# A change to a kernel

A Trainium2 kernel in Tile for eight cores. Each change is traced through the code before it is run; then its result is given, and at the end why.

## The reference

~~~python
import numpy as np
import jax
import jax.numpy as jnp
def _softmax(x, axis=-1):
    return jax.nn.softmax(x, axis=axis)
def _gelu(x):
    return jax.nn.gelu(x, approximate=True)
def _silu(x):
    return jax.nn.silu(x)
def _sigmoid(x):
    return jax.nn.sigmoid(x)
def _layernorm(x, axis=-1, eps=1e-05):
    m = jnp.mean(x, axis=axis, keepdims=True)
    v = jnp.var(x, axis=axis, keepdims=True)
    return (x - m) / jnp.sqrt(v + eps)
def _scatter_add(tgt, idx, src, axis=0):
    return tgt.at[idx].add(src)
def _segment_sum(src, seg, n):
    return jax.ops.segment_sum(src, seg, n)
kernel_name = 'mk_adaln_d1_jaxref_r8_9ac680'
def setup_float32(seed: int=0):
    np.random.seed(seed)
    _w = jnp.asarray
    def _L0_attn_setup():
        import jax, jax.numpy as jnp
        import numpy as np
        B, S, D = (1, 512, 128)
        H, W = (16, 64)
        HD = D // H
        key = jax.random.key(0)
        k1, k2, k3 = jax.random.split(key, 3)
        x = jax.random.normal(k1, (B, S, D), dtype=jnp.float32)
        w_qkv = jax.random.normal(k2, (D, 3 * D), dtype=jnp.float32) * 0.02
        w_out = jax.random.normal(k3, (D, D), dtype=jnp.float32) * 0.02
        return {'x': x, 'w_qkv': w_qkv, 'w_out': w_out}
    _L0_attn_in = _L0_attn_setup()
    def _L0_ffn_setup():
        import jax, jax.numpy as jnp
        import numpy as np
        DIM = 128
        HID = 352
        E = 8
        TOPK = 2
        B, S = (4, 128)
        key = jax.random.key(0)
        k_x, k_g, k1, k2, k3 = jax.random.split(key, 5)
        scale_d = 1.0 / np.sqrt(DIM)
        scale_h = 1.0 / np.sqrt(HID)
        return {'x': jax.random.normal(k_x, (B, S, DIM), dtype=jnp.float32), 'Wg': jax.random.normal(k_g, (E, DIM), dtype=jnp.float32) * scale_d, 'W1': jax.random.normal(k1, (E, HID, DIM), dtype=jnp.float32) * scale_d, 'W3': jax.random.normal(k3, (E, HID, DIM), dtype=jnp.float32) * scale_d, 'W2': jax.random.normal(k2, (E, DIM, HID), dtype=jnp.float32) * scale_h}
    _L0_ffn_in = _L0_ffn_setup()
    _L0_c = _w((lambda *s: np.random.randn(*s).astype(np.float32) * 0.05)(8, 128))
    _L0_wmod = _w((lambda *s: np.random.randn(*s).astype(np.float32) * 0.05)(128, 6 * 128) * 128 ** (-0.5))
    _d = {'L0_attn_x': _L0_attn_in['x'], 'L0_attn_w_qkv': _L0_attn_in['w_qkv'], 'L0_attn_w_out': _L0_attn_in['w_out'], 'L0_ffn_Wg': _L0_ffn_in['Wg'], 'L0_ffn_W1': _L0_ffn_in['W1'], 'L0_ffn_W3': _L0_ffn_in['W3'], 'L0_ffn_W2': _L0_ffn_in['W2'], 'L0_c': _L0_c, 'L0_wmod': _L0_wmod}
    _x0 = _d['L0_attn_x']
    _d['L0_attn_x'] = jax.random.normal(jax.random.fold_in(jax.random.key(0), 1), (8, 256, 128), dtype=_x0.dtype)
    del _x0
    return _d
def reference_float32(L0_attn_x, L0_attn_w_qkv, L0_attn_w_out, L0_ffn_Wg, L0_ffn_W1, L0_ffn_W3, L0_ffn_W2, L0_c, L0_wmod):
    def _L0_attn_ref(x, w_qkv, w_out):
        import jax, jax.numpy as jnp
        import numpy as np
        B, S, D = (1, 512, 128)
        H, W = (16, 64)
        HD = D // H
        b, s, d = x.shape
        qkv = x @ w_qkv
        q, k, v = jnp.split(qkv, 3, axis=-1)
        to_heads = lambda t: t.reshape(b, s, H, HD).transpose(0, 2, 1, 3)
        q, k, v = map(to_heads, (q, k, v))
        C = s // W
        qc = q.reshape(b, H, C, W, HD)
        kc = k.reshape(b, H, C, W, HD)
        vc = v.reshape(b, H, C, W, HD)
        zero = jnp.zeros_like(kc[:, :, :1])
        k_prev = jnp.concatenate([zero, kc[:, :, :-1]], axis=2)
        v_prev = jnp.concatenate([jnp.zeros_like(vc[:, :, :1]), vc[:, :, :-1]], axis=2)
        kcat = jnp.concatenate([k_prev, kc], axis=3)
        vcat = jnp.concatenate([v_prev, vc], axis=3)
        scores = jnp.einsum('bhcqd,bhckd->bhcqk', qc, kcat) / HD ** 0.5
        wq = jnp.arange(W)
        jk = jnp.arange(2 * W)
        ci = jnp.arange(C)
        causal = wq[:, None] + W >= jk[None, :]
        valid = ci[:, None, None] * W + jk[None, None, :] - W >= 0
        mask = causal[None] & valid
        scores = jnp.where(mask[None, None], scores, -jnp.inf)
        attn = jax.nn.softmax(scores, axis=-1)
        out = jnp.einsum('bhcqk,bhckd->bhcqd', attn, vcat)
        out = out.reshape(b, H, s, HD).transpose(0, 2, 1, 3).reshape(b, s, d)
        return out @ w_out
    def _L0_ffn_ref(x, Wg, W1, W3, W2):
        import jax, jax.numpy as jnp
        import numpy as np
        DIM = 128
        HID = 352
        E = 8
        TOPK = 2
        B, S = (4, 128)
        Bsz, Ssz, D = x.shape
        xt = x.reshape(Bsz * Ssz, D)
        scores = xt @ Wg.T
        top_vals, top_idx = jax.lax.top_k(scores, TOPK)
        weights = jax.nn.softmax(top_vals, axis=-1)
        h1 = jnp.einsum('td,ehd->teh', xt, W1)
        h3 = jnp.einsum('td,ehd->teh', xt, W3)
        expert_out = jnp.einsum('teh,edh->ted', jax.nn.silu(h1) * h3, W2)
        idx = top_idx[:, :, None]
        sel = jnp.take_along_axis(expert_out, idx, axis=1)
        out = jnp.sum(sel * weights[:, :, None], axis=1)
        return out.reshape(Bsz, Ssz, D)
    x = L0_attn_x
    mod = (_silu(L0_c) @ L0_wmod).reshape(L0_c.shape[0], 6, 1, -1)
    sa, ca, ga, sb, cb, gb = (mod[:, 0], mod[:, 1], mod[:, 2], mod[:, 3], mod[:, 4], mod[:, 5])
    ga = (2 * (ga >= 0) - 1) * jnp.maximum(jnp.abs(ga), 0.25)
    gb = (2 * (gb >= 0) - 1) * jnp.maximum(jnp.abs(gb), 0.25)
    h = _layernorm(x, axis=-1) * (1 + ca) + sa
    x = x + ga * _L0_attn_ref(h, L0_attn_w_qkv, L0_attn_w_out)
    h = _layernorm(x, axis=-1) * (1 + cb) + sb
    x = x + gb * _L0_ffn_ref(h, L0_ffn_Wg, L0_ffn_W1, L0_ffn_W3, L0_ffn_W2)
    return x
_drawn_inputs = setup_float32
def setup_float32(seed=0):
    import zlib
    import numpy as np
    out = dict(_drawn_inputs(seed))
    spreads = {}
    factors = {'L0_attn_w_qkv': 8.0, 'L0_attn_w_out': 8.0}
    for name, (base, spread) in spreads.items():
        noise = np.random.default_rng([zlib.crc32(name.encode()), seed]).standard_normal(out[name].shape)
        drawn = base * np.exp(spread * noise) if base else spread * noise
        out[name] = jnp.asarray(drawn.astype(out[name].dtype))
    for name, factor in factors.items():
        out[name] = (out[name] * factor).astype(out[name].dtype)
    return out
def setup_inputs():
    return {k: jnp.asarray(v).astype(jnp.bfloat16) for k, v in setup_float32(0).items()}
def reference(**inputs):
    out = reference_float32(**{k: v.astype(jnp.float32) for k, v in inputs.items()})
    return jax.tree.map(lambda v: v.astype(jnp.bfloat16), out)
~~~

## The kernel

This version passes the check below.

~~~python
import concourse.bass as bass
import concourse.tile as tile
from concourse import mybir
BF = mybir.dt.bfloat16
F32 = mybir.dt.float32
ALU = mybir.AluOpType
AF = mybir.ActivationFunctionType
ET = mybir.EngineType
SH = ("core_a", "core_b", "hbm")
NEG = -1e30
def input_shard_spec():
    return {
        "L0_attn_x": (SH, None, None),
        "L0_c": (SH, None),
        "L0_ffn_W1": (SH, None, None),
        "L0_ffn_W3": (SH, None, None),
        "L0_ffn_W2": (SH, None, None),
    }
def kernel(tc, ins, outs):
    with tc.sbuf_pool(name="sb", bufs=1) as sb, \
         tc.tile_pool(name="ps", bufs=1, space=bass.MemoryType.PSUM) as pp:
        with tc.manual_schedule(engines={ET.PE, ET.Activation, ET.DVE, ET.Pool}):
            emit(tc, sb, pp, ins, outs[0])
def emit(tc, sb, pp, ins, out_d):
    nc = tc.nc
    V, S, G, T = nc.vector, nc.scalar, nc.gpsimd, nc.tensor
    x_d, c_d, wmod_d = ins["L0_attn_x"], ins["L0_c"], ins["L0_wmod"]
    wqkv_d, wout_d, wg_d = ins["L0_attn_w_qkv"], ins["L0_attn_w_out"], ins["L0_ffn_Wg"]
    w1_d, w3_d, w2_d = ins["L0_ffn_W1"], ins["L0_ffn_W3"], ins["L0_ffn_W2"]
    GRP = [list(range(8))]
    def bank(name, dt=F32):
        n = 512 if dt == F32 else 1024
        return pp.tile([128, n], dt, name=name, tag="b", bufs=7)
    def st(shape, dt, name):
        return sb.tile(shape, dt, name=name)
    x = st([128, 2, 128], BF, "x")
    nc.sync.dma_start(out=x[:], in_=x_d[0].rearrange("(t p) d -> p t d", p=128))
    wqkv = st([128, 384], BF, "wqkv")
    nc.scalar.dma_start(out=wqkv[:], in_=wqkv_d[:, :])
    ccol = st([128, 1], BF, "ccol")
    nc.sync.dma_start(out=ccol[:], in_=c_d[:, :].rearrange("o p -> p o"))
    wmod = st([128, 768], BF, "wmod")
    nc.scalar.dma_start(out=wmod[:], in_=wmod_d[:, :])
    S.preload_act_table_set("natural_log_exp_and_others")
    zb = st([128, 256], BF, "zb")
    V.memset(zb[:], 0.0)
    junk = pp.tile([128, 512], F32, name="junk", tag="junk", bufs=1)
    def warm(n):
        for _ in range(n):
            T.matmul(junk[:, 0:256], lhsT=zb[:, 0:128], rhs=zb[:], start=True, stop=True)
    w1r = st([128, 3, 128], BF, "w1r")
    w3r = st([128, 3, 128], BF, "w3r")
    w2r = st([128, 384], BF, "w2r")
    for wr_, wd in ((w1r, w1_d), (w3r, w3_d)):
        V.memset(wr_[96:128], 0.0)
        nc.sync.dma_start(out=wr_[0:117], in_=wd[0, 0:351].rearrange("(p c) d -> p c d", c=3))
    V.memset(w2r[:, 352:384], 0.0)
    nc.sync.dma_start(out=w2r[:, 0:352], in_=w2_d[0])
    for wr_, wd in ((w1r, w1_d), (w3r, w3_d)):
        nc.sync.dma_start(out=wr_[117:118, 0, :], in_=wd[0, 351:352])
    wout = st([128, 128], BF, "wout")
    nc.sync.dma_start(out=wout[:], in_=wout_d[:, :])
    wgr = st([8, 128], BF, "wgr")
    nc.sync.dma_start(out=wgr[:], in_=wg_d[:, :])
    eps = st([128, 1], F32, "eps")
    V.memset(eps[:], 1e-5)
    ident = st([128, 128], BF, "ident")
    V.memset(ident[:], 0.0)
    G.affine_select(out=ident[:], in_=ident[:], compare_op=ALU.not_equal, fill=1.0, base=0,
                    pattern=[[-1, 128]], channel_multiplier=1)
    mk = st([128, 2, 64], BF, "mk")
    V.memset(mk[:], 0.0)
    G.affine_select(out=mk[64:128], in_=mk[64:128], compare_op=ALU.is_ge, fill=NEG, base=0,
                    pattern=[[0, 2], [1, 64]], channel_multiplier=-1)
    mk0 = st([128, 2, 64], BF, "mk0")
    G.tensor_copy(out=mk0[:], in_=mk[:])
    G.memset(mk0[0:64, 0, :], NEG)
    wqv = st([128, 4, 4, 32], BF, "wqv")
    V.memset(wqv[:], 0.0)
    for j in range(4):
        G.tensor_copy(out=wqv[:, j, :, 8 * j:8 * j + 8],
                      in_=wqkv[:, 0:128].rearrange("p (g k) -> p g k", k=32)[:, :, 8 * j:8 * j + 8])
    hT = st([128, 320], BF, "hT")
    V.memset(hT[:, 0:64], 0.0)
    kT = st([128, 320], BF, "kT")
    V.memset(kT[:, 0:64], 0.0)
    om = st([128, 4, 32], BF, "om")
    V.memset(om[:], 0.0)
    for j in range(4):
        V.memset(om[:, j, 8 * j:8 * j + 8], 1.0)
    mhalf = st([128, 1], F32, "mhalf")
    V.memset(mhalf[:], -0.5)
    vm = st([128, 4, 4, 4, 32], BF, "vm")
    G.memset(vm[:, 0:2], 0.0)
    G.memset(vm[:, 2:4], 0.0)
    warm(10)
    st1 = st([128, 2, 6], F32, "st1")
    mv1 = st([128, 2, 2], F32, "mv1")
    xn1 = st([128, 2, 128], BF, "xn1")
    ec = st([128, 1], F32, "ec")
    e1 = st([128, 1], F32, "e1")
    er = st([128, 1], F32, "er")
    sc = st([128, 128], BF, "sc")
    l1 = st([128, 2], F32, "l1")
    r1 = st([128, 2], F32, "r1")
    S.activation(ec[:], ccol[:], AF.Exp, scale=-1.0)
    V.bn_stats(out=st1[:, 0, :], in_=x[:, 0, :])
    V.bn_stats(out=st1[:, 1, :], in_=x[:, 1, :])
    V.bn_aggr(out=mv1[:, 0, :], in_=st1[:, 0, :])
    V.bn_aggr(out=mv1[:, 1, :], in_=st1[:, 1, :])
    S.activation(l1[:], mv1[:, :, 1], AF.Ln, bias=eps[:])
    S.activation(r1[:], l1[:], AF.Exp, scale=-0.5)
    V.tensor_scalar(out=e1[:], in0=ec[:], scalar1=1.0, scalar2=None, op0=ALU.add)
    V.reciprocal(out=er[:], in_=e1[:])
    V.tensor_tensor(out=sc[:], in0=ccol[:, 0:1].to_broadcast([128, 128]), in1=er[:, 0:1].to_broadcast([128, 128]),
                    op=ALU.mult)
    mps = bank("mps")
    mcol = st([128, 4], F32, "mcol")
    for k, j in enumerate((0, 1, 3, 4)):
        T.matmul(mps[:, k:k + 1], lhsT=wmod[:, 128 * j:128 * j + 128], rhs=sc[:, 0:1], start=True, stop=True)
    xt = bank("xt", BF)
    for t in range(2):
        V.tensor_scalar(out=xn1[:, t, :], in0=x[:, t, :], scalar1=mv1[:, t, 0:1], scalar2=r1[:, t:t + 1],
                        op0=ALU.subtract, op1=ALU.mult)
        T.transpose(xt[:, 128 * t:128 * t + 128], xn1[:, t, :], ident[:])
        if t == 0:
            S.copy(mcol[:, 0:4:2], mps[:, 0:4:2])
            S.activation(mcol[:, 1:4:2], mps[:, 1:4:2], AF.Identity, bias=1.0)
    for t in range(2):
        V.tensor_scalar(out=hT[:, 64 + 128 * t:192 + 128 * t], in0=xt[:, 128 * t:128 * t + 128], scalar1=mcol[:, 1:2],
                        scalar2=mcol[:, 0:1], op0=ALU.mult, op1=ALU.add)
    qv = st([128, 4, 256], BF, "qv")
    def qk(t):
        cs = slice(64 + 128 * t, 192 + 128 * t)
        kps = bank("kps")
        T.matmul(kps[:, 0:128], lhsT=wqkv[:, 128:256], rhs=hT[:, cs], start=True, stop=True)
        qps = bank("qps")
        for j in range(4):
            T.matmul(qps[:, 128 * j:128 * j + 128], lhsT=wqv[:, j].rearrange("p g k -> p (g k)"), rhs=hT[:, cs],
                     start=True, stop=True)
        qs = qps[:].rearrange("p (j w) -> p j w", j=4)
        qd = qv[:, :, 128 * t:128 * t + 128]
        if t == 0:
            S.copy(kT[:, cs], kps[:, 0:128])
            V.tensor_copy(out=qd[:, 0:2], in_=qs[:, 0:2])
            S.copy(qd[:, 2:4], qs[:, 2:4])
        else:
            V.tensor_copy(out=kT[:, cs], in_=kps[:, 0:128])
            V.tensor_copy(out=qd, in_=qs)
    pt = st([128, 2, 4, 2, 4, 64], BF, "pt")
    qv4 = qv[:].rearrange("p j (c w) -> p j c w", w=64)
    atT = st([128, 2, 128], BF, "atT")
    rec = st([128, 2, 128], F32, "rec")
    SP = {}
    def masks(p):
        m = mk0 if p == 0 else mk
        SP[p] = [bank("sp%d" % g) for g in range(4)]
        for g in range(4):
            T.matmul(SP[p][g][:].rearrange("p (c j w) -> p c j w", c=2, j=4), lhsT=ident[:],
                     rhs=m[:].unsqueeze(2).to_broadcast([128, 2, 4, 64]), start=True, stop=False,
                     skip_group_check=True)
    def scores(p):
        for ci in range(2):
            c = 2 * p + ci
            for g in range(4):
                r = slice(32 * g, 32 * g + 32)
                T.matmul(SP[p][g][:, 256 * ci:256 * ci + 256].rearrange("p (j w) -> p j w", j=4),
                         lhsT=kT[r, 64 * c:64 * c + 128], rhs=qv4[r, :, c, :], start=False, stop=True,
                         skip_group_check=True)
    def exps(p, gs):
        for g in gs:
            S.activation(pt[:, p, g].rearrange("p c j w -> p (c j w)"), SP[p][g][:], AF.Exp, scale=8.0 ** -0.5)
    def attend(p):
        av = bank("av")
        for j in range(4):
            for g in range(4):
                T.matmul(av[32 * g:32 * g + 32, 128:256].rearrange("p (c w) -> p c w", c=2), lhsT=om[:, j, :],
                         rhs=pt[:, p, g, :, j, :], start=(j == 0), stop=(j == 3), skip_group_check=True,
                         tile_position=(0, 32 * g))
        for ci in range(2):
            for j in range(4):
                for g in range(4):
                    T.matmul(av[32 * g:32 * g + 32, 64 * ci:64 * ci + 64], lhsT=vm[:, 2 * p + ci, j, g, :],
                             rhs=pt[:, p, g, ci, j, :], start=(j == 0), stop=(j == 3), skip_group_check=True,
                             tile_position=(0, 32 * g))
        return av
    x1 = st([128, 2, 128], F32, "x1")
    xn2 = st([128, 2, 128], BF, "xn2")
    h2T = st([128, 2, 128], BF, "h2T")
    xw = st([128, 2, 8, 128], BF, "xw")
    sm = [st([128, 64], F32, "sm%d" % t) for t in range(2)]
    wr = st([128, 2, 8], BF, "wr")
    lnd = st([128, 128], F32, "lnd")
    def norm_out(t, av):
        if t == 0:
            S.activation(lnd[:], av[:, 128:256], AF.Ln)
            S.activation(rec[:, t, :], lnd[:], AF.Exp, scale=-1.0)
        else:
            V.reciprocal(out=rec[:, t, :], in_=av[:, 128:256])
        V.tensor_tensor(out=atT[:, t, :], in0=av[:, 0:128], in1=rec[:, t, :], op=ALU.mult)
        op = bank("op")
        T.matmul(op[:, 0:128], lhsT=atT[:, t, :], rhs=woutg[:], start=True, stop=True)
        return op
    def ln2_a(t, op):
        s = sm[t]
        V.tensor_tensor(out=x1[:, t, :], in0=op[:, 0:128], in1=x[:, t, :], op=ALU.add)
        V.bn_stats(out=s[:, 0:6], in_=x1[:, t, :])
        V.bn_aggr(out=s[:, 8:10], in_=s[:, 0:6])
        if t == 0:
            S.activation(s[:, 10:11], s[:, 9:10], AF.Ln, bias=eps[:])
            S.activation(s[:, 11:12], s[:, 10:11], AF.Exp, scale=-0.5)
        else:
            V.tensor_scalar(out=s[:, 10:11], in0=s[:, 9:10], scalar1=1e-5, scalar2=None, op0=ALU.add)
            G.tensor_tensor(out=s[:, 11:12], in0=s[:, 10:11], in1=mhalf[:], op=ALU.pow)
    def ln2_b(t):
        s = sm[t]
        V.tensor_scalar(out=xn2[:, t, :], in0=x1[:, t, :], scalar1=s[:, 8:9], scalar2=s[:, 11:12],
                        op0=ALU.subtract, op1=ALU.mult)
        xp = bank("xp", BF)
        T.transpose(xp[:, 0:128], xn2[:, t, :], ident[:])
        V.tensor_scalar(out=h2T[:, t, :], in0=xp[:, 0:128], scalar1=mcol[:, 3:4], scalar2=mcol[:, 2:3],
                        op0=ALU.mult, op1=ALU.add)
    def route_a(t):
        s = sm[t]
        rp = bank("rp")
        T.matmul(rp[:, 0:8], lhsT=h2T[:, t, :], rhs=wgT[:], start=True, stop=True)
        V.max(out=s[:, 16:24], in_=rp[:, 0:8])
        V.tensor_scalar(out=s[:, 24:25], in0=s[:, 16:17], scalar1=s[:, 17:18], scalar2=-0.5, op0=ALU.add, op1=ALU.mult)
        S.activation(s[:, 32:40], rp[:, 0:8], AF.Tanh, bias=s[:, 24:25])
        V.tensor_scalar(out=s[:, 40:48], in0=rp[:, 0:8], scalar1=s[:, 17:18], scalar2=0.5, op0=ALU.is_ge, op1=ALU.mult)
        V.scalar_tensor_tensor(out=wr[:, t, :], in0=s[:, 32:40], scalar=1.0, in1=s[:, 40:48], op0=ALU.add, op1=ALU.mult)
    def route_b(t, i):
        wp = bank("wp")
        for k in range(4):
            T.matmul(wp[:, 128 * k:128 * k + 128], lhsT=wr[:, t, 4 * i + k:4 * i + k + 1].to_broadcast([128, 128]),
                     rhs=ident[:], start=True, stop=True)
        V.tensor_tensor(out=xw[:, t, 4 * i:4 * i + 4, :], in0=wp[:].rearrange("p (e t) -> p e t", e=4),
                        in1=h2T[:, t, :].unsqueeze(1).to_broadcast([128, 4, 128]), op=ALU.mult)
    s1 = st([128, 2, 3, 8, 128], BF, "s1")
    gt = st([128, 2, 3, 8, 128], BF, "gt")
    wall = st([128, 3, 8, 384], BF, "wall")
    wloc = st([128, 3, 384], BF, "wloc")
    def flat(a):
        return a.rearrange("p a b -> p (a b)")
    def h1_stage(t, i, hf):
        h1 = bank("h1")
        for k in range(4):
            T.matmul(h1[:, 128 * k:128 * k + 128], lhsT=wall[:, i, 4 * hf + k, 0:128], rhs=h2T[:, t, :],
                     start=True, stop=True)
        S.activation(flat(s1[:, t, i, 4 * hf:4 * hf + 4, :]), h1[:], AF.Silu)
    def h3_stage(t, i, hf):
        h3 = bank("h3")
        for k in range(4):
            T.matmul(h3[:, 128 * k:128 * k + 128], lhsT=wall[:, i, 4 * hf + k, 128:256], rhs=xw[:, t, 4 * hf + k, :],
                     start=True, stop=True)
        V.tensor_tensor(out=flat(gt[:, t, i, 4 * hf:4 * hf + 4, :]), in0=h3[:],
                        in1=flat(s1[:, t, i, 4 * hf:4 * hf + 4, :]), op=ALU.mult)
    def y_stage(t, i, hf, y):
        for k in range(4):
            e = 4 * hf + k
            T.matmul(y[:, 0:128], lhsT=gt[:, t, i, e, :], rhs=wall[:, i, e, 256:384],
                     start=(i == 0 and e == 0), stop=(i == 2 and e == 7))
    ob = st([128, 2, 128], BF, "ob")
    yg = st([128, 2, 128], F32, "yg")
    allo = [st([128, 8, 128], BF, "allo%d" % t) for t in range(2)]
    units = [(i, hf) for i in range(3) for hf in range(2)]
    def finish(t, y):
        V.scalar_tensor_tensor(out=yg[:, t, :], in0=y[:, 0:128], scalar=4.0, in1=gab[:, 128:256],
                               op0=ALU.mult, op1=ALU.mult)
        V.tensor_tensor(out=ob[:, t, :], in0=yg[:, t, :], in1=x1[:, t, :], op=ALU.add)
        with tc.collective(replica_groups=GRP, shared_outs=[allo[t][:]], sems=1) as cc:
            cc.remote_dma_broadcast_einops(flat(allo[t][:]), ob[:, t, :], remote_sem=cc.sems[0],
                                           repeat="R (a b) f -> S (R a) (b f)", sizes={"a": 16, "b": 8})
            cc.wait_inc(cc.sems[0], 16, acquire=[allo[t][:]])
        nc.sync.dma_start(out=out_d[:, 128 * t:128 * t + 128, :].rearrange("r (a b) d -> r a (b d)", a=16),
                          in_=flat(allo[t][:]))
    masks(0)
    qk(0)
    scores(0)
    qk(1)
    exps(0, range(4))
    vps = bank("vps")
    for c in range(4):
        T.matmul(vps[:, 128 * c:128 * c + 128], lhsT=hT[:, 64 * c:64 * c + 128], rhs=wqkv[:, 256:384],
                 start=True, stop=True)
    vsrc = vps[:].rearrange("p (c g k) -> p c g k", g=4, k=32)
    for j in range(4):
        V.tensor_copy(out=vm[:, :, j, :, 8 * j:8 * j + 8], in_=vsrc[:, :, :, 8 * j:8 * j + 8])
    w2v = w2r[:].rearrange("p (k c) -> p c k", c=3)
    for i in range(3):
        wt = bank("wt", BF)
        T.transpose(wt[:, 0:128], w1r[:, i, :], ident[:])
        T.transpose(wt[:, 128:256], w3r[:, i, :], ident[:])
        T.transpose(wt[:, 256:384], w2v[:, i, :], ident[:])
        V.tensor_copy(out=wloc[:, i, :], in_=wt[:, 0:384])
    with tc.collective(replica_groups=GRP, shared_outs=[wall[:]], sems=3) as cc:
        for i in range(3):
            cc.remote_dma_broadcast_einops(wall[:, i], wloc[:, i], remote_sem=cc.sems[i], repeat="R p f -> S p R f")
        for i in range(3):
            cc.wait_inc(cc.sems[i], 16, acquire=[wall[:, i]])
    masks(1)
    scores(1)
    exps(1, range(2))
    gps = bank("gps")
    T.matmul(gps[:, 0:128], lhsT=sc[:], rhs=wmod[:, 256:384], start=True, stop=True)
    T.matmul(gps[:, 128:256], lhsT=sc[:], rhs=wmod[:, 640:768], start=True, stop=True)
    sg = st([128, 256], F32, "sg")
    ab = st([128, 256], F32, "ab")
    gab = st([128, 256], F32, "gab")
    V.tensor_scalar(out=sg[:], in0=gps[:, 0:256], scalar1=0.0, scalar2=0.5, op0=ALU.is_ge, op1=ALU.subtract)
    V.tensor_tensor(out=ab[:], in0=gps[:, 0:256], in1=sg[:], op=ALU.mult)
    V.scalar_tensor_tensor(out=gab[:], in0=ab[:], scalar=0.125, in1=sg[:], op0=ALU.max, op1=ALU.mult)
    woutg = st([128, 128], BF, "woutg")
    V.scalar_tensor_tensor(out=woutg[:], in0=wout[:], scalar=4.0, in1=gab[:, 0:128], op0=ALU.mult, op1=ALU.mult)
    wgt_ps = bank("wgt_ps", BF)
    T.transpose(wgt_ps[:, 0:8], wgr[:], ident[0:8, 0:8])
    wgT = st([128, 8], BF, "wgT")
    V.tensor_copy(out=wgT[:], in_=wgt_ps[:, 0:8])
    av0 = attend(0)
    op0 = norm_out(0, av0)
    exps(1, range(2, 4))
    ln2_a(0, op0)
    av1 = attend(1)
    S.preload_act_table_set("silu_and_others")
    ln2_b(0)
    route_a(0)
    h1_stage(0, *units[0])
    h1_stage(0, *units[1])
    route_b(0, 0)
    route_b(0, 1)
    op1 = norm_out(1, av1)
    h1_stage(0, *units[2])
    y0 = bank("y0")
    h3_stage(0, *units[0])
    h1_stage(0, *units[3])
    h3_stage(0, *units[1])
    y_stage(0, *units[0], y0)
    ln2_a(1, op1)
    h1_stage(0, *units[4])
    h3_stage(0, *units[2])
    y_stage(0, *units[1], y0)
    ln2_b(1)
    h1_stage(0, *units[5])
    h3_stage(0, *units[3])
    y_stage(0, *units[2], y0)
    route_a(1)
    h1_stage(1, *units[0])
    h3_stage(0, *units[4])
    y_stage(0, *units[3], y0)
    route_b(1, 0)
    h1_stage(1, *units[1])
    h3_stage(0, *units[5])
    y_stage(0, *units[4], y0)
    route_b(1, 1)
    h1_stage(1, *units[2])
    y_stage(0, *units[5], y0)
    y1 = bank("y1")
    h3_stage(1, *units[0])
    finish(0, y0)
    for u in range(1, 6):
        if u + 2 < 6:
            h1_stage(1, *units[u + 2])
        h3_stage(1, *units[u])
        y_stage(1, *units[u - 1], y1)
    y_stage(1, *units[5], y1)
    finish(1, y1)
~~~

## The check

Each version is built for the chip and then run in the instruction-level simulator with its race detector on. The run must end, and the outputs must be finite and agree with the reference within bounds. A version can fail by a data race, a semaphore race, a deadlock, NaN or inf, wrong values, a read of memory that it has not written, or a refusal by the build. The simulator fills memory that was never written with NaN and refuses most reads of bytes that still belong to an earlier tile. Tile gives a tile its slot at its first write; tiles of one tag take their slots in the order in which the code first writes them, while other ready work may be reordered; a deadlock over slots is found when the kernel is built.

## Change 1, to the kernel above

~~~diff
--- before.py
+++ after.py
@@ -28,26 +28,34 @@
     wqkv_d, wout_d, wg_d = ins["L0_attn_w_qkv"], ins["L0_attn_w_out"], ins["L0_ffn_Wg"]
     w1_d, w3_d, w2_d = ins["L0_ffn_W1"], ins["L0_ffn_W3"], ins["L0_ffn_W2"]
     GRP = [list(range(8))]
-    def bank(name, dt=F32):
-        n = 512 if dt == F32 else 1024
-        return pp.tile([128, n], dt, name=name, tag="b", bufs=7)
+    def bank(tag, name, dt=F32):
+        return pp.tile([128, 512 if dt == F32 else 1024], dt, name=name, tag=tag, bufs=1)
     def st(shape, dt, name):
         return sb.tile(shape, dt, name=name)
+    def flat(a):
+        return a.rearrange("p a b -> p (a b)")
+    S.preload_act_table_set("natural_log_exp_and_others")
     x = st([128, 2, 128], BF, "x")
     nc.sync.dma_start(out=x[:], in_=x_d[0].rearrange("(t p) d -> p t d", p=128))
-    wqkv = st([128, 384], BF, "wqkv")
-    nc.scalar.dma_start(out=wqkv[:], in_=wqkv_d[:, :])
     ccol = st([128, 1], BF, "ccol")
     nc.sync.dma_start(out=ccol[:], in_=c_d[:, :].rearrange("o p -> p o"))
     wmod = st([128, 768], BF, "wmod")
-    nc.scalar.dma_start(out=wmod[:], in_=wmod_d[:, :])
-    S.preload_act_table_set("natural_log_exp_and_others")
+    nc.sync.dma_start(out=wmod[:], in_=wmod_d[:, :])
+    wqkv = st([128, 384], BF, "wqkv")
+    nc.scalar.dma_start(out=wqkv[:], in_=wqkv_d[:, :])
     zb = st([128, 256], BF, "zb")
     V.memset(zb[:], 0.0)
-    junk = pp.tile([128, 512], F32, name="junk", tag="junk", bufs=1)
-    def warm(n):
-        for _ in range(n):
-            T.matmul(junk[:, 0:256], lhsT=zb[:, 0:128], rhs=zb[:], start=True, stop=True)
+    ident = st([128, 128], BF, "ident")
+    V.memset(ident[:], 0.0)
+    G.affine_select(out=ident[:], in_=ident[:], compare_op=ALU.not_equal, fill=1.0, base=0,
+                    pattern=[[-1, 128]], channel_multiplier=1)
+    mk = st([128, 2, 64], BF, "mk")
+    V.memset(mk[:], 0.0)
+    G.affine_select(out=mk[64:128], in_=mk[64:128], compare_op=ALU.is_ge, fill=NEG, base=0,
+                    pattern=[[0, 2], [1, 64]], channel_multiplier=-1)
+    mk0 = st([128, 2, 64], BF, "mk0")
+    G.tensor_copy(out=mk0[:], in_=mk[:])
+    G.memset(mk0[0:64, 0, :], NEG)
     w1r = st([128, 3, 128], BF, "w1r")
     w3r = st([128, 3, 128], BF, "w3r")
     w2r = st([128, 384], BF, "w2r")
@@ -64,22 +72,8 @@
     nc.sync.dma_start(out=wgr[:], in_=wg_d[:, :])
     eps = st([128, 1], F32, "eps")
     V.memset(eps[:], 1e-5)
-    ident = st([128, 128], BF, "ident")
-    V.memset(ident[:], 0.0)
-    G.affine_select(out=ident[:], in_=ident[:], compare_op=ALU.not_equal, fill=1.0, base=0,
-                    pattern=[[-1, 128]], channel_multiplier=1)
-    mk = st([128, 2, 64], BF, "mk")
-    V.memset(mk[:], 0.0)
-    G.affine_select(out=mk[64:128], in_=mk[64:128], compare_op=ALU.is_ge, fill=NEG, base=0,
-                    pattern=[[0, 2], [1, 64]], channel_multiplier=-1)
-    mk0 = st([128, 2, 64], BF, "mk0")
-    G.tensor_copy(out=mk0[:], in_=mk[:])
-    G.memset(mk0[0:64, 0, :], NEG)
     wqv = st([128, 4, 4, 32], BF, "wqv")
     V.memset(wqv[:], 0.0)
-    for j in range(4):
-        G.tensor_copy(out=wqv[:, j, :, 8 * j:8 * j + 8],
-                      in_=wqkv[:, 0:128].rearrange("p (g k) -> p g k", k=32)[:, :, 8 * j:8 * j + 8])
     hT = st([128, 320], BF, "hT")
     V.memset(hT[:, 0:64], 0.0)
     kT = st([128, 320], BF, "kT")
@@ -91,146 +85,208 @@
     mhalf = st([128, 1], F32, "mhalf")
     V.memset(mhalf[:], -0.5)
     vm = st([128, 4, 4, 4, 32], BF, "vm")
-    G.memset(vm[:, 0:2], 0.0)
-    G.memset(vm[:, 2:4], 0.0)
-    warm(10)
+    junk = bank("H", "junk")
+    def warm(n, t=None):
+        t = t or junk
+        for _ in range(n):
+            T.matmul(t[:, 0:256], lhsT=zb[:, 0:128], rhs=zb[:], start=True, stop=True)
+    pt = st([128, 2, 4, 2, 4, 64], BF, "pt")
+    SP = [[None] * 4, [None] * 4]
+    def mask(p, g, tag):
+        m = mk0 if p == 0 else mk
+        SP[p][g] = bank(tag, "sp%d" % g)
+        T.matmul(SP[p][g][:].rearrange("p (c j w) -> p c j w", c=2, j=4), lhsT=ident[:],
+                 rhs=m[:].unsqueeze(2).to_broadcast([128, 2, 4, 64]), start=True, stop=False,
+                 skip_group_check=True)
+    warm(8)
+    for g in range(4):
+        mask(0, g, "ABCD"[g])
     st1 = st([128, 2, 6], F32, "st1")
     mv1 = st([128, 2, 2], F32, "mv1")
     xn1 = st([128, 2, 128], BF, "xn1")
     ec = st([128, 1], F32, "ec")
     e1 = st([128, 1], F32, "e1")
     er = st([128, 1], F32, "er")
+    sc1 = st([128, 1], BF, "sc1")
     sc = st([128, 128], BF, "sc")
     l1 = st([128, 2], F32, "l1")
     r1 = st([128, 2], F32, "r1")
     S.activation(ec[:], ccol[:], AF.Exp, scale=-1.0)
-    V.bn_stats(out=st1[:, 0, :], in_=x[:, 0, :])
-    V.bn_stats(out=st1[:, 1, :], in_=x[:, 1, :])
-    V.bn_aggr(out=mv1[:, 0, :], in_=st1[:, 0, :])
-    V.bn_aggr(out=mv1[:, 1, :], in_=st1[:, 1, :])
-    S.activation(l1[:], mv1[:, :, 1], AF.Ln, bias=eps[:])
-    S.activation(r1[:], l1[:], AF.Exp, scale=-0.5)
     V.tensor_scalar(out=e1[:], in0=ec[:], scalar1=1.0, scalar2=None, op0=ALU.add)
+    for t in range(2):
+        V.bn_stats(out=st1[:, t, :], in_=x[:, t, :])
+        V.bn_aggr(out=mv1[:, t, :], in_=st1[:, t, :])
+        S.activation(l1[:, t:t + 1], mv1[:, t, 1:2], AF.Ln, bias=eps[:])
+        S.activation(r1[:, t:t + 1], l1[:, t:t + 1], AF.Exp, scale=-0.5)
     V.reciprocal(out=er[:], in_=e1[:])
-    V.tensor_tensor(out=sc[:], in0=ccol[:, 0:1].to_broadcast([128, 128]), in1=er[:, 0:1].to_broadcast([128, 128]),
-                    op=ALU.mult)
-    mps = bank("mps")
+    V.tensor_tensor(out=sc1[:], in0=ccol[:], in1=er[:], op=ALU.mult)
+    mps = bank("G", "mps")
     mcol = st([128, 4], F32, "mcol")
-    for k, j in enumerate((0, 1, 3, 4)):
-        T.matmul(mps[:, k:k + 1], lhsT=wmod[:, 128 * j:128 * j + 128], rhs=sc[:, 0:1], start=True, stop=True)
-    xt = bank("xt", BF)
+    for k, j in enumerate((0, 3, 1, 4)):
+        T.matmul(mps[:, k:k + 1], lhsT=wmod[:, 128 * j:128 * j + 128], rhs=sc1[:], start=True, stop=True)
+    xt = bank("E", "xt", BF)
     for t in range(2):
         V.tensor_scalar(out=xn1[:, t, :], in0=x[:, t, :], scalar1=mv1[:, t, 0:1], scalar2=r1[:, t:t + 1],
                         op0=ALU.subtract, op1=ALU.mult)
         T.transpose(xt[:, 128 * t:128 * t + 128], xn1[:, t, :], ident[:])
-        if t == 0:
-            S.copy(mcol[:, 0:4:2], mps[:, 0:4:2])
-            S.activation(mcol[:, 1:4:2], mps[:, 1:4:2], AF.Identity, bias=1.0)
-    for t in range(2):
-        V.tensor_scalar(out=hT[:, 64 + 128 * t:192 + 128 * t], in0=xt[:, 128 * t:128 * t + 128], scalar1=mcol[:, 1:2],
-                        scalar2=mcol[:, 0:1], op0=ALU.mult, op1=ALU.add)
+    S.copy(mcol[:, 0:2], mps[:, 0:2])
+    S.activation(mcol[:, 2:4], mps[:, 2:4], AF.Identity, bias=1.0)
+    V.tensor_scalar(out=hT[:, 64:192], in0=xt[:, 0:128], scalar1=mcol[:, 2:3], scalar2=mcol[:, 0:1],
+                    op0=ALU.mult, op1=ALU.add)
+    S.activation(hT[:, 192:320], xt[:, 128:256], AF.Identity, scale=mcol[:, 2:3], bias=mcol[:, 0:1])
+    for j in range(4):
+        G.tensor_copy(out=wqv[:, j, :, 8 * j:8 * j + 8],
+                      in_=wqkv[:, 0:128].rearrange("p (g k) -> p g k", k=32)[:, :, 8 * j:8 * j + 8])
+    G.tensor_tensor(out=sc[:], in0=ccol[:, 0:1].to_broadcast([128, 128]), in1=er[:, 0:1].to_broadcast([128, 128]),
+                    op=ALU.mult)
+    G.memset(vm[:, 0:2], 0.0)
+    G.memset(vm[:, 2:4], 0.0)
     qv = st([128, 4, 256], BF, "qv")
-    def qk(t):
+    wloc = st([128, 3, 384], BF, "wloc")
+    wall = st([128, 3, 8, 384], BF, "wall")
+    w2v = w2r[:].rearrange("p (k c) -> p c k", c=3)
+    wt01 = bank("F", "wt01", BF)
+    def wt(i, o):
+        T.transpose(o[:, 0:128], w1r[:, i, :], ident[:])
+        T.transpose(o[:, 128:256], w3r[:, i, :], ident[:])
+        T.transpose(o[:, 256:384], w2v[:, i, :], ident[:])
+    kps = bank("H", "kps")
+    def kq(t, qps):
         cs = slice(64 + 128 * t, 192 + 128 * t)
-        kps = bank("kps")
-        T.matmul(kps[:, 0:128], lhsT=wqkv[:, 128:256], rhs=hT[:, cs], start=True, stop=True)
-        qps = bank("qps")
+        T.matmul(kps[:, 128 * t:128 * t + 128], lhsT=wqkv[:, 128:256], rhs=hT[:, cs], start=True, stop=True)
         for j in range(4):
             T.matmul(qps[:, 128 * j:128 * j + 128], lhsT=wqv[:, j].rearrange("p g k -> p (g k)"), rhs=hT[:, cs],
                      start=True, stop=True)
-        qs = qps[:].rearrange("p (j w) -> p j w", j=4)
-        qd = qv[:, :, 128 * t:128 * t + 128]
-        if t == 0:
-            S.copy(kT[:, cs], kps[:, 0:128])
-            V.tensor_copy(out=qd[:, 0:2], in_=qs[:, 0:2])
-            S.copy(qd[:, 2:4], qs[:, 2:4])
-        else:
-            V.tensor_copy(out=kT[:, cs], in_=kps[:, 0:128])
-            V.tensor_copy(out=qd, in_=qs)
-    pt = st([128, 2, 4, 2, 4, 64], BF, "pt")
+    wt(1, wt01[:, 0:384])
+    wt(2, wt01[:, 384:768])
+    qps0 = bank("G", "qps0")
+    kq(0, qps0)
+    wt(0, xt[:, 256:640])
+    V.tensor_copy(out=wloc[:, 1, :], in_=wt01[:, 0:384])
+    S.copy(kT[:, 64:192], kps[:, 0:128])
+    V.tensor_copy(out=qv[:, 0:2, 0:128], in_=qps0[:, 0:256].rearrange("p (j w) -> p j w", j=2))
+    S.copy(qv[:, 2:4, 0:128], qps0[:, 256:512].rearrange("p (j w) -> p j w", j=2))
+    V.tensor_copy(out=wloc[:, 2, :], in_=wt01[:, 384:768])
+    qps1 = bank("F", "qps1")
+    kq(1, qps1)
+    S.copy(kT[:, 192:320], kps[:, 128:256])
+    V.tensor_copy(out=wloc[:, 0, :], in_=xt[:, 256:640])
+    CH = (1, 2, 0)
+    with tc.collective(replica_groups=GRP, shared_outs=[wall[:]], sems=3) as cc:
+        for k, i in enumerate(CH):
+            cc.remote_dma_broadcast_einops(wall[:, i], wloc[:, i], remote_sem=cc.sems[k], repeat="R p f -> S p R f")
+        for k, i in enumerate(CH):
+            cc.wait_inc(cc.sems[k], 16, acquire=[wall[:, i]])
     qv4 = qv[:].rearrange("p j (c w) -> p j c w", w=64)
     atT = st([128, 2, 128], BF, "atT")
     rec = st([128, 2, 128], F32, "rec")
-    SP = {}
-    def masks(p):
-        m = mk0 if p == 0 else mk
-        SP[p] = [bank("sp%d" % g) for g in range(4)]
-        for g in range(4):
-            T.matmul(SP[p][g][:].rearrange("p (c j w) -> p c j w", c=2, j=4), lhsT=ident[:],
-                     rhs=m[:].unsqueeze(2).to_broadcast([128, 2, 4, 64]), start=True, stop=False,
-                     skip_group_check=True)
-    def scores(p):
+    def scores(p, gs):
         for ci in range(2):
             c = 2 * p + ci
-            for g in range(4):
+            for g in gs:
                 r = slice(32 * g, 32 * g + 32)
                 T.matmul(SP[p][g][:, 256 * ci:256 * ci + 256].rearrange("p (j w) -> p j w", j=4),
                          lhsT=kT[r, 64 * c:64 * c + 128], rhs=qv4[r, :, c, :], start=False, stop=True,
                          skip_group_check=True)
-    def exps(p, gs):
-        for g in gs:
-            S.activation(pt[:, p, g].rearrange("p c j w -> p (c j w)"), SP[p][g][:], AF.Exp, scale=8.0 ** -0.5)
-    def attend(p):
-        av = bank("av")
+    def exps(p, g):
+        S.activation(pt[:, p, g].rearrange("p c j w -> p (c j w)"), SP[p][g][:], AF.Exp, scale=8.0 ** -0.5)
+    def attend(p, av, gs):
         for j in range(4):
-            for g in range(4):
+            for g in gs:
                 T.matmul(av[32 * g:32 * g + 32, 128:256].rearrange("p (c w) -> p c w", c=2), lhsT=om[:, j, :],
                          rhs=pt[:, p, g, :, j, :], start=(j == 0), stop=(j == 3), skip_group_check=True,
                          tile_position=(0, 32 * g))
         for ci in range(2):
             for j in range(4):
-                for g in range(4):
+                for g in gs:
                     T.matmul(av[32 * g:32 * g + 32, 64 * ci:64 * ci + 64], lhsT=vm[:, 2 * p + ci, j, g, :],
                              rhs=pt[:, p, g, ci, j, :], start=(j == 0), stop=(j == 3), skip_group_check=True,
                              tile_position=(0, 32 * g))
-        return av
-    x1 = st([128, 2, 128], F32, "x1")
+    scores(0, range(4))
+    for g in range(4):
+        exps(0, g)
+    vps = bank("E", "vps")
+    for c in range(4):
+        T.matmul(vps[:, 128 * c:128 * c + 128], lhsT=hT[:, 64 * c:64 * c + 128], rhs=wqkv[:, 256:384],
+                 start=True, stop=True)
+    vsrc = vps[:].rearrange("p (c g k) -> p c g k", g=4, k=32)
+    for j in range(4):
+        V.tensor_copy(out=vm[:, :, j, :, 8 * j:8 * j + 8], in_=vsrc[:, :, :, 8 * j:8 * j + 8])
+    V.tensor_copy(out=qv[:, :, 128:256], in_=qps1[:].rearrange("p (j w) -> p j w", j=4))
+    mask(1, 0, "G")
+    mask(1, 1, "H")
+    gps = bank("F", "gps")
+    T.matmul(gps[:, 0:128], lhsT=sc[:], rhs=wmod[:, 256:384], start=True, stop=True)
+    T.matmul(gps[:, 128:256], lhsT=sc[:], rhs=wmod[:, 640:768], start=True, stop=True)
+    sg = st([128, 256], F32, "sg")
+    ab = st([128, 256], F32, "ab")
+    gab = st([128, 256], F32, "gab")
+    gb = st([128, 128], BF, "gb")
+    woutg = st([128, 128], BF, "woutg")
+    wgT = st([128, 8], BF, "wgT")
+    V.tensor_scalar(out=sg[:], in0=gps[:, 0:256], scalar1=0.0, scalar2=0.5, op0=ALU.is_ge, op1=ALU.subtract)
+    V.tensor_tensor(out=ab[:], in0=gps[:, 0:256], in1=sg[:], op=ALU.mult)
+    V.scalar_tensor_tensor(out=gab[:], in0=ab[:], scalar=0.125, in1=sg[:], op0=ALU.max, op1=ALU.mult)
+    V.scalar_tensor_tensor(out=woutg[:], in0=wout[:], scalar=4.0, in1=gab[:, 0:128], op0=ALU.mult, op1=ALU.mult)
+    G.tensor_scalar(out=gb[:], in0=gab[:, 128:256], scalar1=4.0, scalar2=None, op0=ALU.mult)
+    scores(1, (0, 1))
+    mask(1, 2, "A")
+    mask(1, 3, "B")
+    scores(1, (2, 3))
+    wgt_ps = bank("F", "wgt_ps", BF)
+    T.transpose(wgt_ps[:, 0:8], wgr[:], ident[0:8, 0:8])
+    av0 = bank("E", "av0")
+    attend(0, av0, range(4))
+    for g in range(4):
+        exps(1, g)
     xn2 = st([128, 2, 128], BF, "xn2")
     h2T = st([128, 2, 128], BF, "h2T")
     xw = st([128, 2, 8, 128], BF, "xw")
     sm = [st([128, 64], F32, "sm%d" % t) for t in range(2)]
     wr = st([128, 2, 8], BF, "wr")
     lnd = st([128, 128], F32, "lnd")
-    def norm_out(t, av):
+    Y = [None, None]
+    def out_proj(t, av, tag):
         if t == 0:
+            V.reciprocal(out=rec[:, t, :], in_=av[:, 128:256])
+        else:
             S.activation(lnd[:], av[:, 128:256], AF.Ln)
             S.activation(rec[:, t, :], lnd[:], AF.Exp, scale=-1.0)
-        else:
-            V.reciprocal(out=rec[:, t, :], in_=av[:, 128:256])
         V.tensor_tensor(out=atT[:, t, :], in0=av[:, 0:128], in1=rec[:, t, :], op=ALU.mult)
-        op = bank("op")
-        T.matmul(op[:, 0:128], lhsT=atT[:, t, :], rhs=woutg[:], start=True, stop=True)
-        return op
-    def ln2_a(t, op):
+        Y[t] = bank(tag, "y%d" % t)
+        T.matmul(Y[t][:, 0:128], lhsT=ident[:], rhs=x[:, t, :], start=True, stop=False, skip_group_check=True)
+        T.matmul(Y[t][:, 0:128], lhsT=atT[:, t, :], rhs=woutg[:], start=False, stop=True, skip_group_check=True)
+    def ln2_stats(t):
         s = sm[t]
-        V.tensor_tensor(out=x1[:, t, :], in0=op[:, 0:128], in1=x[:, t, :], op=ALU.add)
-        V.bn_stats(out=s[:, 0:6], in_=x1[:, t, :])
+        V.bn_stats(out=s[:, 0:6], in_=Y[t][:, 0:128])
         V.bn_aggr(out=s[:, 8:10], in_=s[:, 0:6])
         if t == 0:
             S.activation(s[:, 10:11], s[:, 9:10], AF.Ln, bias=eps[:])
             S.activation(s[:, 11:12], s[:, 10:11], AF.Exp, scale=-0.5)
         else:
-            V.tensor_scalar(out=s[:, 10:11], in0=s[:, 9:10], scalar1=1e-5, scalar2=None, op0=ALU.add)
+            G.tensor_tensor(out=s[:, 10:11], in0=s[:, 9:10], in1=eps[:], op=ALU.add)
             G.tensor_tensor(out=s[:, 11:12], in0=s[:, 10:11], in1=mhalf[:], op=ALU.pow)
-    def ln2_b(t):
+    def ln2_apply(t, tag):
         s = sm[t]
-        V.tensor_scalar(out=xn2[:, t, :], in0=x1[:, t, :], scalar1=s[:, 8:9], scalar2=s[:, 11:12],
+        V.tensor_scalar(out=xn2[:, t, :], in0=Y[t][:, 0:128], scalar1=s[:, 8:9], scalar2=s[:, 11:12],
                         op0=ALU.subtract, op1=ALU.mult)
-        xp = bank("xp", BF)
+        xp = bank(tag, "xp", BF)
         T.transpose(xp[:, 0:128], xn2[:, t, :], ident[:])
-        V.tensor_scalar(out=h2T[:, t, :], in0=xp[:, 0:128], scalar1=mcol[:, 3:4], scalar2=mcol[:, 2:3],
+        V.tensor_scalar(out=h2T[:, t, :], in0=xp[:, 0:128], scalar1=mcol[:, 3:4], scalar2=mcol[:, 1:2],
                         op0=ALU.mult, op1=ALU.add)
-    def route_a(t):
+    def route(t, tag):
         s = sm[t]
-        rp = bank("rp")
+        rp = bank(tag, "rp")
         T.matmul(rp[:, 0:8], lhsT=h2T[:, t, :], rhs=wgT[:], start=True, stop=True)
         V.max(out=s[:, 16:24], in_=rp[:, 0:8])
-        V.tensor_scalar(out=s[:, 24:25], in0=s[:, 16:17], scalar1=s[:, 17:18], scalar2=-0.5, op0=ALU.add, op1=ALU.mult)
-        S.activation(s[:, 32:40], rp[:, 0:8], AF.Tanh, bias=s[:, 24:25])
+        S.activation(s[:, 24:25], s[:, 17:18], AF.Tanh, scale=-1.0, bias=s[:, 16:17])
         V.tensor_scalar(out=s[:, 40:48], in0=rp[:, 0:8], scalar1=s[:, 17:18], scalar2=0.5, op0=ALU.is_ge, op1=ALU.mult)
-        V.scalar_tensor_tensor(out=wr[:, t, :], in0=s[:, 32:40], scalar=1.0, in1=s[:, 40:48], op0=ALU.add, op1=ALU.mult)
-    def route_b(t, i):
-        wp = bank("wp")
+        V.scalar_tensor_tensor(out=s[:, 32:40], in0=rp[:, 0:8], scalar=s[:, 16:17], in1=s[:, 40:48], op0=ALU.is_ge,
+                               op1=ALU.subtract)
+        V.scalar_tensor_tensor(out=wr[:, t, :], in0=s[:, 32:40], scalar=s[:, 24:25], in1=s[:, 40:48], op0=ALU.mult,
+                               op1=ALU.add)
+    def weigh(t, i, tag):
+        wp = bank(tag, "wp")
         for k in range(4):
             T.matmul(wp[:, 128 * k:128 * k + 128], lhsT=wr[:, t, 4 * i + k:4 * i + k + 1].to_broadcast([128, 128]),
                      rhs=ident[:], start=True, stop=True)
@@ -238,129 +294,76 @@
                         in1=h2T[:, t, :].unsqueeze(1).to_broadcast([128, 4, 128]), op=ALU.mult)
     s1 = st([128, 2, 3, 8, 128], BF, "s1")
     gt = st([128, 2, 3, 8, 128], BF, "gt")
-    wall = st([128, 3, 8, 384], BF, "wall")
-    wloc = st([128, 3, 384], BF, "wloc")
-    def flat(a):
-        return a.rearrange("p a b -> p (a b)")
-    def h1_stage(t, i, hf):
-        h1 = bank("h1")
+    w2g = st([128, 3, 8, 128], BF, "w2g")
+    def scale_w2(i):
+        G.tensor_tensor(out=w2g[:, i], in0=wall[:, i, :, 256:384], in1=gb[:].unsqueeze(1).to_broadcast([128, 8, 128]),
+                        op=ALU.mult)
+    def h1_stage(t, i, hf, tag):
+        h1 = bank(tag, "h1")
         for k in range(4):
             T.matmul(h1[:, 128 * k:128 * k + 128], lhsT=wall[:, i, 4 * hf + k, 0:128], rhs=h2T[:, t, :],
                      start=True, stop=True)
         S.activation(flat(s1[:, t, i, 4 * hf:4 * hf + 4, :]), h1[:], AF.Silu)
-    def h3_stage(t, i, hf):
-        h3 = bank("h3")
+    def h3_stage(t, i, hf, tag):
+        h3 = bank(tag, "h3")
         for k in range(4):
             T.matmul(h3[:, 128 * k:128 * k + 128], lhsT=wall[:, i, 4 * hf + k, 128:256], rhs=xw[:, t, 4 * hf + k, :],
                      start=True, stop=True)
         V.tensor_tensor(out=flat(gt[:, t, i, 4 * hf:4 * hf + 4, :]), in0=h3[:],
                         in1=flat(s1[:, t, i, 4 * hf:4 * hf + 4, :]), op=ALU.mult)
-    def y_stage(t, i, hf, y):
+    def y_stage(t, i, hf):
         for k in range(4):
             e = 4 * hf + k
-            T.matmul(y[:, 0:128], lhsT=gt[:, t, i, e, :], rhs=wall[:, i, e, 256:384],
-                     start=(i == 0 and e == 0), stop=(i == 2 and e == 7))
+            T.matmul(Y[t][:, 0:128], lhsT=gt[:, t, i, e, :], rhs=w2g[:, i, e, :], start=False, stop=True,
+                     skip_group_check=True)
     ob = st([128, 2, 128], BF, "ob")
-    yg = st([128, 2, 128], F32, "yg")
     allo = [st([128, 8, 128], BF, "allo%d" % t) for t in range(2)]
-    units = [(i, hf) for i in range(3) for hf in range(2)]
-    def finish(t, y):
-        V.scalar_tensor_tensor(out=yg[:, t, :], in0=y[:, 0:128], scalar=4.0, in1=gab[:, 128:256],
-                               op0=ALU.mult, op1=ALU.mult)
-        V.tensor_tensor(out=ob[:, t, :], in0=yg[:, t, :], in1=x1[:, t, :], op=ALU.add)
+    units = [(i, hf) for i in CH for hf in range(2)]
+    def finish(t):
+        V.tensor_copy(out=ob[:, t, :], in_=Y[t][:, 0:128])
         with tc.collective(replica_groups=GRP, shared_outs=[allo[t][:]], sems=1) as cc:
             cc.remote_dma_broadcast_einops(flat(allo[t][:]), ob[:, t, :], remote_sem=cc.sems[0],
                                            repeat="R (a b) f -> S (R a) (b f)", sizes={"a": 16, "b": 8})
             cc.wait_inc(cc.sems[0], 16, acquire=[allo[t][:]])
         nc.sync.dma_start(out=out_d[:, 128 * t:128 * t + 128, :].rearrange("r (a b) d -> r a (b d)", a=16),
                           in_=flat(allo[t][:]))
-    masks(0)
-    qk(0)
-    scores(0)
-    qk(1)
-    exps(0, range(4))
-    vps = bank("vps")
-    for c in range(4):
-        T.matmul(vps[:, 128 * c:128 * c + 128], lhsT=hT[:, 64 * c:64 * c + 128], rhs=wqkv[:, 256:384],
-                 start=True, stop=True)
-    vsrc = vps[:].rearrange("p (c g k) -> p c g k", g=4, k=32)
-    for j in range(4):
-        V.tensor_copy(out=vm[:, :, j, :, 8 * j:8 * j + 8], in_=vsrc[:, :, :, 8 * j:8 * j + 8])
-    w2v = w2r[:].rearrange("p (k c) -> p c k", c=3)
-    for i in range(3):
-        wt = bank("wt", BF)
-        T.transpose(wt[:, 0:128], w1r[:, i, :], ident[:])
-        T.transpose(wt[:, 128:256], w3r[:, i, :], ident[:])
-        T.transpose(wt[:, 256:384], w2v[:, i, :], ident[:])
-        V.tensor_copy(out=wloc[:, i, :], in_=wt[:, 0:384])
-    with tc.collective(replica_groups=GRP, shared_outs=[wall[:]], sems=3) as cc:
-        for i in range(3):
-            cc.remote_dma_broadcast_einops(wall[:, i], wloc[:, i], remote_sem=cc.sems[i], repeat="R p f -> S p R f")
-        for i in range(3):
-            cc.wait_inc(cc.sems[i], 16, acquire=[wall[:, i]])
-    masks(1)
-    scores(1)
-    exps(1, range(2))
-    gps = bank("gps")
-    T.matmul(gps[:, 0:128], lhsT=sc[:], rhs=wmod[:, 256:384], start=True, stop=True)
-    T.matmul(gps[:, 128:256], lhsT=sc[:], rhs=wmod[:, 640:768], start=True, stop=True)
-    sg = st([128, 256], F32, "sg")
-    ab = st([128, 256], F32, "ab")
-    gab = st([128, 256], F32, "gab")
-    V.tensor_scalar(out=sg[:], in0=gps[:, 0:256], scalar1=0.0, scalar2=0.5, op0=ALU.is_ge, op1=ALU.subtract)
-    V.tensor_tensor(out=ab[:], in0=gps[:, 0:256], in1=sg[:], op=ALU.mult)
-    V.scalar_tensor_tensor(out=gab[:], in0=ab[:], scalar=0.125, in1=sg[:], op0=ALU.max, op1=ALU.mult)
-    woutg = st([128, 128], BF, "woutg")
-    V.scalar_tensor_tensor(out=woutg[:], in0=wout[:], scalar=4.0, in1=gab[:, 0:128], op0=ALU.mult, op1=ALU.mult)
-    wgt_ps = bank("wgt_ps", BF)
-    T.transpose(wgt_ps[:, 0:8], wgr[:], ident[0:8, 0:8])
-    wgT = st([128, 8], BF, "wgT")
+    scale_w2(CH[0])
+    out_proj(0, av0, "C")
     V.tensor_copy(out=wgT[:], in_=wgt_ps[:, 0:8])
-    av0 = attend(0)
-    op0 = norm_out(0, av0)
-    exps(1, range(2, 4))
-    ln2_a(0, op0)
-    av1 = attend(1)
+    ln2_stats(0)
+    scale_w2(CH[1])
+    av1 = bank("E", "av1")
+    attend(1, av1, range(4))
+    out_proj(1, av1, "D")
     S.preload_act_table_set("silu_and_others")
-    ln2_b(0)
-    route_a(0)
-    h1_stage(0, *units[0])
-    h1_stage(0, *units[1])
-    route_b(0, 0)
-    route_b(0, 1)
-    op1 = norm_out(1, av1)
-    h1_stage(0, *units[2])
-    y0 = bank("y0")
-    h3_stage(0, *units[0])
-    h1_stage(0, *units[3])
-    h3_stage(0, *units[1])
-    y_stage(0, *units[0], y0)
-    ln2_a(1, op1)
-    h1_stage(0, *units[4])
-    h3_stage(0, *units[2])
-    y_stage(0, *units[1], y0)
-    ln2_b(1)
-    h1_stage(0, *units[5])
-    h3_stage(0, *units[3])
-    y_stage(0, *units[2], y0)
-    route_a(1)
-    h1_stage(1, *units[0])
-    h3_stage(0, *units[4])
-    y_stage(0, *units[3], y0)
-    route_b(1, 0)
-    h1_stage(1, *units[1])
-    h3_stage(0, *units[5])
-    y_stage(0, *units[4], y0)
-    route_b(1, 1)
-    h1_stage(1, *units[2])
-    y_stage(0, *units[5], y0)
-    y1 = bank("y1")
-    h3_stage(1, *units[0])
-    finish(0, y0)
-    for u in range(1, 6):
-        if u + 2 < 6:
-            h1_stage(1, *units[u + 2])
-        h3_stage(1, *units[u])
-        y_stage(1, *units[u - 1], y1)
-    y_stage(1, *units[5], y1)
-    finish(1, y1)
+    ln2_apply(0, "F")
+    h1 = iter("GHABGHABGHABGHAB")
+    h3 = iter("EFEFEFEFEFEFEFEF")
+    U = [(t, i, hf) for t in range(2) for i, hf in units]
+    route(0, "G")
+    h1_stage(*U[0], "H")
+    h1_stage(*U[1], "A")
+    ln2_stats(1)
+    scale_w2(CH[2])
+    weigh(0, 0, "E")
+    h1_stage(*U[2], "B")
+    weigh(0, 1, "F")
+    ln2_apply(1, "G")
+    n1 = 3
+    HB = "GHAB"
+    for k in range(12):
+        if k == 1:
+            route(1, "G")
+        if k == 2:
+            weigh(1, 0, "G")
+        if k == 3:
+            weigh(1, 1, "G")
+        h3_stage(*U[k], "EF"[k % 2])
+        if k + 3 < 12:
+            h1_stage(*U[k + 3], "HAB"[(k + 3) % 3])
+        if k >= 1:
+            y_stage(*U[k - 1])
+        if k == 7:
+            finish(0)
+    y_stage(*U[11])
+    finish(1)
~~~

### Trace

1. Hunks in the diff's order.
 - `bank` takes a tag; eight tags A to H, `bufs=1`, one 2 KiB bank each. `flat` and the table preload move up. `wmod` loads on sync. `ident`, `mk`, `mk0` move up.
 - The `wqv` copies and `vm` memsets move later on Pool. `junk` shares H. Masks become `mask(p, g, tag)`.
 - Layernorm 1 statistics are per `t`; `sc1` is new; `mcol` is reordered; half of `hT` goes to ScalarE; `sc` goes to Pool.
 - Weight transposes use `wt01` (F) and `xt` (E); the broadcast runs in order `CH = (1, 2, 0)`.
 - Scores, exps and attend take group lists. `Y[t]` (C, D) holds residual, projection and FFN sum. `gb` and `w2g` are new on Pool.
 - `route` gets new arithmetic; `finish` is one copy; the tail loop runs 12 units.

2. Space. PSUM is 8 tags of one bank, and a partition has 8 banks. `bank` gives 512 fp32 or 1024 bf16, 2048 bytes either way. SBUF gains `w2g`, 3*8*128*2 = 6144 bytes, and loses `x1` and `yg`, 1024 each, so growth is small.

3. Can one-slot tags deadlock? First-write chains:
 - A: sp0(p0), sp2(p1), h1. B: sp1(p0), sp3(p1), h1.
 - C: sp2(p0), y0. D: sp3(p0), y1.
 - E: xt, vps, av0, av1, wp, h3. F: wt01, qps1, gps, wgt_ps, xp, wp, h3.
 - G: mps, qps0, sp0(p1), rp, xp, rp, wp, wp. H: junk, kps, sp1(p1), h1.

 `qps1` waits for both `wt01` copies; DVE emits them after the `qv` copy that needs only `kq(0)`. `vps` waits for `wloc[:, 0, :]`, emitted earlier on DVE. `mask(1, 0, "G")` follows both `qps0` readers, and `gps` follows the `qps1` copy. `mask(1, 2, "A")` needs `exps(0, 0)`, already ahead on ScalarE. Every wait points back to earlier code, with no crossing through step 3's chains.

4. Tail loop. Before it, U[0], U[1], U[2] use H, A, B. At k=0, h3 U[0] is on E and h1 U[3] on H, after Silu U[0]. At k=1, `route(1, "G")` follows the `xp` read. At k=2 and 3, `weigh(1, 0)` and `weigh(1, 1)` fill `xw` for t=1 before U[6]. At k=6, `y_stage(*U[5])` ends t=0, and `finish(0)` at k=7 comes after. At k=11, h3 U[11] is followed by y for U[10], then `y_stage(*U[11])` and `finish(1)`. All twelve are summed once.

5. Do the `Y` accumulations survive? The identity matmul has `start=True`; the Trainium skill's PSUM page says this clears the bank's bits over the written quadrants and sets those of the output columns. Projection and 24 FFN matmuls per `t` use `start=False`, so they add. C and D have no later tile, so nothing clears those bits midway. The reads by `bn_stats` leave the bits untouched and are tracked reads. Value: x + attention projection + FFN, with gate B carried by `w2g`.

6. `attend` starts several groups in a bank. For each g the sums finish over j=0..3 before ci=0 starts, and ci=0 finishes before ci=1. Different g are different 32-partition quadrants. No open group has its bits cleared.

7. `mcol`: j order (0, 3, 1, 4) gives column 0 = sa, 1 = sb, 2 = 1+ca, 3 = 1+cb. `hT` uses 2 and 0; `h2T` uses 3 and 1. The names match the reference.

8. First reads. `wqv` is copied on Pool before `kq(0)` in code and zeroed by DVE earlier. `vm` is zeroed before `vsrc` copies. `gb` reads SBUF `gab`, so Pool touches no PSUM. `scale_w2` runs for all three of `CH` before the loop, covering `w2g`. Row 117 and the zero rows of `w1r` and `w3r` are written as the transposes need.

9. Broadcast. Chunk `i = CH[k]` is sent and awaited on `cc.sems[k]` in both loops, 16 each; `acquire=[wall[:, i]]` names the same chunk. Each semaphore serves one chunk, so the three streams' increments do not mix.

10. Gate. `sg` is ±0.5, `ab` = |g|/2, `gab` = max(|g|/2, 0.125)·sg, which is a quarter of the signed gate; times 4 in `woutg` and `gb` restores it.

11. Are the routing weights still the softmax of the two best scores? Let v1, v2 be the top scores and d = v1 - v2. The old code set the bias to `-0.5*(v1+v2)`, so Tanh saw ±d/2, and 0.5*(1+tanh(d/2)) = sigmoid(d).

 The new line is `S.activation(s[:, 24:25], s[:, 17:18], AF.Tanh, scale=-1.0, bias=s[:, 16:17])`, which is tanh(-v2 + v1) = tanh(d). Next, `s[:, 40:48]` is 0.5 for both selected experts. `s[:, 32:40]` is 1-0.5 = 0.5 for the best, -0.5 for the second, 0 elsewhere. So the best gets 0.5 + 0.5*tanh(d) = sigmoid(2d), the second sigmoid(-2d).

 Is d halved elsewhere? `wgT` is a plain copy of the transposed `wgr`, `rp` is a plain matmul, and `V.max` reads `rp` unscaled. Nothing halves it.

12. Size. With scores of about unit spread, a typical d is 0.57: 0.64 is wanted, about 0.76 is used. The expert outputs' spread is about 0.6, so their difference is about 0.84; times 0.12 and a gate floored at 0.25 this is about 0.025 rms, with extremes near 0.1. That is well above bf16 rounding for many outputs. The exact bounds are not printed.

13. Weighing. Slots, accumulation bits, first writes, semaphore pairing and operand placement all close. The routing weight is wrong on every schedule, with sums still one and values finite. The forecast is wrong values; the remaining doubt is a bound loose enough to admit an error of a few hundredths.

Verdict before the run: it gives wrong values (chance of passing: 17 in 100).

### Result

The version gave wrong values.

~~~text
AssertionError: relative error 2.015826e-02 > 2e-2
assert 0.020158262288668776 < 0.02
~~~

## Trying a fix

Step 11 found this fault: the new Tanh line receives d, not d/2. The error 2.015826e-02 over the bound 2e-2 is its size in the output. A repair that keeps the Tanh form must halve d; scaling `wgT` by 0.5 does so with one line, leaving `route` unchanged.

~~~diff
--- before.py
+++ after.py
@@ -330,5 +330,5 @@
     scale_w2(CH[0])
     out_proj(0, av0, "C")
-    V.tensor_copy(out=wgT[:], in_=wgt_ps[:, 0:8])
+    V.tensor_scalar(out=wgT[:], in0=wgt_ps[:, 0:8], scalar1=0.5, scalar2=None, op0=ALU.mult)
     ln2_stats(0)
     scale_w2(CH[1])
~~~

Halving by a power of two is exact for these bf16 weights, so ranking and both `is_ge` tests stay the same, while Tanh now sees d/2 and the weights become sigmoid(d) and sigmoid(-d). Engine, operands and instruction order are unchanged, so no new race or slot wait arises. The remaining risk is that bf16 rounding in `w2g` or elsewhere supplied much of the error; a routing error near 0.025 already explains most of it. Chance of passing: 94 in 100.

The patched version passed the check.

The run bears out the cause: with d halved the outputs are within the bound. It does not confirm the size: the failing figure, 2.015826e-02, is the whole relative error, rounding included, so it is not the size of the routing fault alone, and no error is printed for the patched version. The bound was missed by under one percent, so the pass alone would be thin evidence; the arithmetic of step 11 settles the cause, and the patch supplies exactly the missing half. The patch cures the fault and gives up nothing but the plain form of the `wgT` copy. The Tanh line was another place to mend, but `scale=-0.5` alone would not do: its bias, `s[:, 16:17]`, needs halving too. The patched version was not run on a chip.

## Why change 1 failed

The deciding rule is arithmetic in the reference and the code: a softmax over two scores is the sigmoid of their difference, and sigmoid(d) is 0.5 + 0.5·tanh(d/2). Before the change the half stood in `scalar2=-0.5`, which set the Tanh bias to minus the midpoint of the two best scores. `wgT` feeds only the router matmul. A chip would compute the same wrong weights (not run).

The trace in hindsight. The forecast was right. Step 11 decided it: sigmoid(2d) where sigmoid(d) is wanted, and "Nothing halves it".

False, step 3: "DVE emits them after the `qv` copy that needs only `kq(0)`". The copy to `wloc[:, 1, :]` is written before that `qv` copy, and only the copy to `wloc[:, 2, :]` after it. Both still precede `kq(1)`, so the conclusion stands, and the version did build and run to its end. The step names five waits and checks no others.

False, step 1: "Scores, exps and attend take group lists". `scores` and `attend` do, but the new `exps(p, g)` takes one group, where the old `exps(p, gs)` took a list. Nothing in the verdict rests on it.

Step 12 rested on estimates of score spread and expert size, with the bound not printed. The error did exceed the bound, but by under one percent of it, so "well above bf16 rounding for many outputs" did not secure the verdict by much.

To carry over. When a change replaces a sigmoid built from Tanh, write out the argument and the final weight for each selected entry, and find where the factor one half now stands; weights that still sum to one do not show it is there.
